# A change to a kernel

A Trainium2 kernel in raw Bass. Each change is traced through the code before it is run; then its result is given, and at the end why.

## The inputs

The reference program's inputs, by name, type and shape:

~~~text
x: float32 [3125, 256]
src: int32 [53125]
dst: int32 [53125]
edge_weight: float32 [53125]
L1_gnn_W_heads: float32 [8, 64, 256]
L1_gnn_b_heads: float32 [8, 64]
L1_gnn_a_heads: float32 [8, 128]
L1_gnn_g_heads: float32 [8, 64]
L1_gnn_beta_heads: float32 [8, 64]
L1_gnn_W_out: float32 [256, 512]
L1_gnn_b_out: float32 [256]
L1_gnn_a_out: float32 [512]
L1_gnn_g_out: float32 [256]
L1_gnn_beta_out: float32 [256]
~~~

## The kernel

This version passes the check below. Parts that the changes do not touch are left out, as marked.

~~~python
import concourse.bass as bass
from concourse import mybir
from contextlib import ExitStack
F32 = mybir.dt.float32
I32 = mybir.dt.int32
BF16 = mybir.dt.bfloat16
FP16 = mybir.dt.float16
U16 = mybir.dt.uint16
ALU = mybir.AluOpType
ACT = mybir.ActivationFunctionType
AX = mybir.AxisListType
P = 128
N = 3125
C = 256
HALF = C // 2
E = 53125
HEADS, D = 8, 64
HD = HEADS * D
T = -(-N // P)
LAST = N - (T - 1) * P
STEP = 12
COLS = -(-E // (P * STEP)) * STEP
FULL = E // COLS
TAIL = E - FULL * COLS
GP = 2
GROUPS = (E + T * (GP * P - 1)) // (GP * P)
CHUNKS = GROUPS * GP
QUAD = 4
QUADS = CHUNKS // QUAD
UNROLL = 4
SLOTS = UNROLL * QUAD
TILE_AT = 2
ROUNDS = CHUNKS // SLOTS
AHEAD = 2
SCATTERED = {"S": 18 * STEP, "D": COLS - (AHEAD + ROUNDS) * STEP}
PLACED = {o: COLS - SCATTERED[o] for o in "SD"}
STATS = 4
RING = 4
W1 = HD + HEADS
W2 = C + 1
PAD_CHUNKS = -(-COLS * (P - FULL) // (2 * P)) * 2
PITCH = CHUNKS + PAD_CHUNKS
REC = 4
BLOCK = 5
EPS = 1e-5
ALPHA = 0.2
assert CHUNKS % SLOTS == 0 and CHUNKS <= 512 and ROUNDS % 2 == 1 and RING * 4 == SLOTS and STEP % RING == 0
assert FULL < P and PITCH * REC % 8 == 0 and min(SCATTERED.values()) >= 2 * STEP
assert T % BLOCK == 0 and PLACED["S"] // STEP > 2 * (T // STATS)
def build(nc, x, src, dst, edge_weight, W_heads, b_heads, a_heads, g_heads, beta_heads,
          W_out, b_out, a_out, g_out, beta_out, out):
    ctx = ExitStack()
    with ctx:
        def sb(name, shape, dt=F32):
            return ctx.enter_context(nc.sbuf_tensor(name, shape, dt))
        def sem(name):
            return ctx.enter_context(nc.semaphore(name))
        ctx.enter_context(nc.allow_non_contiguous_dma(reason="small weight vectors"))
        bank = [ctx.enter_context(nc.psum_tensor(f"bank{i}", [P, 512], F32)) for i in range(8)]
        table_a = nc.dram_tensor("table_a", (T * P, HALF), F32, kind="Internal").ap()
        table_b = nc.dram_tensor("table_b", (T * P, HALF), F32, kind="Internal").ap()
        records = {o: nc.dram_tensor(f"records_{o}", (P * PITCH, REC), F32, kind="Internal").ap() for o in "SD"}
        table_1 = nc.dram_tensor("table_1", (T * P, W1), F32, kind="Internal").ap()
        table_2 = nc.dram_tensor("table_2", (T * P, W2), F32, kind="Internal").ap()
# ... lines 65 to 70 left out
        before = sb("before", [P, P])
# ... lines 72 to 75 left out
        def carve(at, a, b):
            return scratch[:, at:at + a * b].rearrange("p (a b) -> p a b", a=a)
# ... lines 78 to 87 left out
        def row_of(n, width=COLS):
            return scratch2[:, n * COLS:n * COLS + width]
# ... lines 90 to 133 left out
        s_lo = {"S": sb("s_lo_S", [P, CHUNKS])[:, :], "D": by_pool[:, :, 2]}
        s_idx = {"S": sb("s_idx_S", [P, CHUNKS], I32)[:, :], "D": sb("s_idx_D", [P, CHUNKS], I32)[:, :]}
        s_w = {"S": sb("s_w_S", [P, CHUNKS])[:, :], "D": by_pool[:, :, 0]}
# ... lines 137 to 149 left out
        def row_slots(a, n):
            return (rows_near if a < SLOTS // 2 else rows_far)[:, a % (SLOTS // 2):a % (SLOTS // 2) + n, :]
# ... lines 152 to 236 left out
        def beside(k):
            return range(k * STEP // SLOTS, (k + 1) * STEP // SLOTS)
        def tile_numbers(engine, o, at, n):
            return nc.values_load_multi_w_load_instructions(
                group_tile[o][0:1, bass.ds(at, n)], engines=[engine], min_val=0, max_val=T - 1,
                skip_runtime_bounds_check_because="clamped to T - 1 when made")[1]
        block = ctx.enter_context(nc.Block())
        @block.sync
        def _(sp):
# ... lines 246 to 268 left out
            sp.wait_ge(normed, T)
            for table, half in ((table_a, 0), (table_b, 1)):
                sp.dma_start(table.rearrange("(t p) c -> p t c", p=P),
                             work[:, :, half * HALF:(half + 1) * HALF]).then_inc(tab_ab, 16)
            def load_placed(o):
                for u in range(2):
                    sp.wait_ge(scattered[o][u], 16 * STEP * ((SCATTERED[o] // STEP + 1 - u) // 2))
                sp.dma_start(by_pool[:, :, :], records[o].rearrange("(p c) f -> p c f", p=P)[:, 0:CHUNKS, :]).then_inc(q_by_pool, 16)
# ... lines 277 to 292 left out
                sp.wait_ge(final_ready, t + 1)
                sp.dma_start(out[t * P:t * P + n, :], final[0:n, t % 4, :]).then_inc(q_out[t % 4], 16)
            for k in range(4):
                sp.wait_ge(q_out[k], 16 * ((T + 3 - k) // 4))
        @block.gpsimd
        def _(pool):
            nc.gpsimd.iota(iota_i[:, :], pattern=[[1, 512]], base=0, channel_multiplier=0).then_inc(iota_made, 1)
            nc.gpsimd.iota(row_i[:, :], pattern=[[0, 1]], base=0, channel_multiplier=1).then_inc(iota_made, 1)
            nc.gpsimd.memset(xs[:, T - 1, :], 0.0).then_inc(pad_row, 1)
            nc.gpsimd.memset(work[:, :, C:HD], 0.0).then_inc(acc_zeroed, 1)
            def gather(table, to, order, c):
                nc.gpsimd.indirect_dma_start(
                    out=to, out_offset=None, in_=table[:, :],
                    in_offset=bass.IndirectOffsetOnAxis(ap=s_idx[order][:, c:c + 1], axis=0),
                ).then_inc(gathered[c % SLOTS], 16)
            def gather_layer0(phase, order, table):
                for c in range(CHUNKS):
                    pool.wait_ge(chunks_summed, phase * CHUNKS + c + 1)
                    gather(table, rows0[:, c % SLOTS, :], order, c)
            def gather_layer1(o, table, width):
                for c in range(CHUNKS):
                    if c >= SLOTS:
                        pool.wait_ge(msg_ready[o], c + 1 - SLOTS)
                    gather(table, row_slots(c % SLOTS, 1)[:, 0, 0:width], "S", c)
            pool.wait_ge(q_zero, 32)
            def scatter(o, r, u, first, before):
                if not first:
                    pool.wait_ge(scattered[o][u], (r - u) * (8 * STEP))
                nc.gpsimd.tensor_copy(rec_now[:, u, :, :].rearrange("p c f -> p (c f)"),
                                      rec[o][:, bass.ds(r * STEP, STEP), :].rearrange("p c f -> p (c f)")).then_inc(rec_staged, 1)
                nc.gpsimd.tensor_copy(idx_now[:, u, 0:STEP], rec_row[o][:, bass.ds(r * STEP, STEP)]).then_inc(rec_staged, 1)
                pool.wait_ge(rec_staged, r * 2 + (before * 2 + 2))
                pool.nop(nofuse=True)
                for b in range(STEP):
                    nc.gpsimd.indirect_dma_start(
                        out=records[o][:, :], out_offset=bass.IndirectOffsetOnAxis(ap=idx_now[:, u, b:b + 1], axis=0),
                        in_=rec_now[:, u, b, :], in_offset=None).then_inc(scattered[o][u], 16)
            def scatter_all(o, before):
                turns = SCATTERED[o] // STEP
                for u in range(2):
                    scatter(o, u, u, True, before)
                if turns >= 4:
                    with pool.Fori(1, turns // 2) as i:
                        for u in range(2):
                            scatter(o, i * 2 + u, u, False, before)
                if turns % 2:
                    scatter(o, turns - 1, 0, False, before)
                for u in range(2):
                    pool.wait_ge(scattered[o][u], 16 * STEP * ((turns + 1 - u) // 2))
            pool.wait_ge(rec_ready, 1)
            scatter_all("S", 0)
            pool.wait_ge(rec_ready, 2)
            scatter_all("D", SCATTERED["S"] // STEP)
            pool.wait_ge(edges_sorted, 1)
            pool.wait_ge(tab_ab, 32)
            gather_layer0(0, "S", table_a)
            nc.gpsimd.memset(acc["D"], 0.0).then_inc(acc_zeroed, 1)
            pool.wait_ge(edges_sorted, 2)
            gather_layer0(1, "D", table_b)
            def clear(o, t, width):
                pool.wait_ge(featT_psum[o], t + 1)
                nc.gpsimd.memset(work[:, t, 0:width], 0.0).then_inc(acc_cleared, 1)
            for t in range(T):
                clear("1", t, HD)
            pool.wait_ge(tab_1[0], 16 * ((T + 1) // 2))
            pool.wait_ge(tab_1[1], 16 * (T // 2))
            gather_layer1("1", table_1, W1)
            pool.wait_ge(q_gains, 16 * 6)
            for t in range(T):
                pool.wait_ge(head_sum, t + 1)
                y = work[:, t, :].rearrange("p (h d) -> p h d", h=HEADS)
                nc.gpsimd.tensor_tensor(y, y, head_mean[:, t, :].unsqueeze(2).to_broadcast([P, HEADS, D]), ALU.subtract).then_inc(centred, 1)
            LAG = 4
            for t in range(T + LAG):
                if t < T:
                    pool.wait_ge(scaled, t + 1)
                    nc.gpsimd.tensor_tensor(work[:, t, :], work[:, t, :], gh[:, :], ALU.mult).then_inc(gained, 1)
                if t >= LAG:
                    clear("2", t - LAG, C)
            pool.wait_ge(tab_2[0], 16 * ((T + 1) // 2))
            pool.wait_ge(tab_2[1], 16 * (T // 2))
            gather_layer1("2", table_2, W2)
            for t in range(T):
                pool.wait_ge(scaled, T + t + 1)
                nc.gpsimd.tensor_tensor(work[:, t, 0:C], work[:, t, 0:C], betao[:, :], ALU.add).then_inc(offset_added, 1)
        @block.scalar
        def _(act):
            def sort_fields(o, i, before, between=None):
                for k in range(STEP):
                    c, slot = i * STEP + k, k % RING
                    if between and k * STATS % STEP == 0:
                        between(k * STATS // STEP)
                    act.wait_ge(lane_ready, i * STEP + (before + k + 1))
                    for f in range(0 if o == "D" else 1, 3):
                        nc.scalar.activation(oh_w[:, slot, f, :], oh_lane[:, slot, :], ACT.Copy, scale=w_part[:, f, bass.ds(c, 1)])
                    nc.scalar.activation(oh_i2[:, slot, :], oh_lane[:, slot, :], ACT.Copy,
                                         scale=index[o][:, 1, bass.ds(c, 1)]).then_inc(fields_ready, 1)
            def normalise(t):
                nc.scalar.activation(norm[:, bass.ds(t, 1), :].rearrange("p t c -> p (t c)"), xs[:, bass.ds(t, 1), :].rearrange("p t c -> p (t c)"),
                                     ACT.Relu, bias=nbias[:, bass.ds(t, 1)], scale=rstd[:, bass.ds(t, 1)]).then_inc(normed, 1)
            half = T // STATS
            with act.Fori(0, half) as i:
                sort_fields("S", i, 0)
            act.wait_ge(moments_ready, T)
            nc.scalar.activation(rstd[:, :], mv[:, :, 1], ACT.Sqrt, bias=eps[:, :]).then_inc(std_ready, 1)
            act.wait_ge(nb_ready, 1)
            with act.Fori(half, 2 * half) as i:
                sort_fields("S", i, 0, lambda u: normalise(i * STATS + (u - STATS * half)))
            for t in range(STATS * half, T):
                normalise(t)
            with act.Fori(2 * half, PLACED["S"] // STEP) as i:
                sort_fields("S", i, 0)
            with act.Fori(0, AHEAD + ROUNDS) as i:
                sort_fields("D", i, PLACED["S"])
            def evacuate_features(o, t, nk):
                act.wait_ge(featT_psum[o], t + 1)
                if t >= 2:
                    act.wait_ge(dense_psum[o], t - 1)
                nc.scalar.copy(featT[:, t % 2, 0:nk], bank[t % 2][:, 0:nk]).then_inc(featT_ready[o], 1)
            for b in range(1, T // BLOCK + 2):
                if b <= T // BLOCK:
                    act.wait_ge(moments_ready, T + b * BLOCK)
                    nc.scalar.activation(rstd[:, (b - 1) * BLOCK:b * BLOCK], mv[:, (b - 1) * BLOCK:b * BLOCK, 1], ACT.Sqrt,
                                         bias=eps[:, :]).then_inc(std_ready, 1)
                    act.wait_ge(nb_ready, 1 + b)
                for t in range((b - 1) * BLOCK, b * BLOCK):
                    if b <= T // BLOCK:
                        normalise(t)
                    if b >= 2:
                        evacuate_features("1", t - BLOCK, C)
            def attend(o):
                heads = HEADS if o == "1" else 1
                def one_hots(q, u):
                    side = u % 2 * QUAD
                    if not isinstance(q, int) or q >= 2:
                        act.wait_ge(oh_ready[o], q - 1)
                    for k in range(QUAD):
                        last = nc.scalar.activation(off_by[:, side + k, :], iota_f[:, 0:P], ACT.Abs, scale=-1.0,
                                                    bias=s_lo["S"][:, bass.ds(q * QUAD + k, 1)])
                    last.then_inc(off_made[o], 1)
                    act.wait_ge(off_made[o], q + 1)
                    nc.scalar.activation(oh[:, u % UNROLL * QUAD:(u % UNROLL + 1) * QUAD, :], off_by[:, side:side + QUAD, :], ACT.Relu,
                                         scale=-1.0, bias=ones[:, 0:1]).then_inc(oh_ready[o], 1)
                def transposed(q, u):
                    act.wait_ge(ohT_psum[o], q + 1)
                    nc.scalar.activation(ohT[:, u % 2, :], bank[u % 2][:, :], ACT.Copy).then_inc(ohT_ready[o], 1)
                def weights(q, u):
                    act.wait_ge(lrelu_ready[o], q + 1)
                    nc.scalar.activation(e_att[:, u % 2, 0:QUAD * heads], lrelu[:, u % 2, 0:QUAD * heads], ACT.Exp,
                                         scale=-1.0).then_inc(e_ready[o], 1)
                def turn(i):
                    for u in range(UNROLL):
                        q = i * UNROLL + u
                        if not isinstance(i, int) or q + 1 < QUADS:
                            weights(i * UNROLL + (u + 1), u + 1)
                        if not isinstance(i, int) or q + 2 < QUADS:
                            transposed(i * UNROLL + (u + 2), u)
                        if not isinstance(i, int) or q + 3 < QUADS:
                            if not isinstance(i, int) or q >= 1:
                                act.wait_ge(sum_ready[o], i * (2 * UNROLL) + 2 * u)
                            one_hots(i * UNROLL + (u + 3), u + 3)
                act.wait_ge(dense_psum[o], T)
                for q in range(3):
                    one_hots(q, q)
# ... lines 457 to 459 left out
                turn(0)
                for i in range(1, ROUNDS - 1):
                    turn(i)
                turn(ROUNDS - 1)
            def elu_exponential(n, slot, y):
                e = neg_exp[:, slot, 0:y.shape[-1]]
                act.wait_ge(offset_added, n + 1)
                if n >= 2:
                    act.wait_ge(z_done, n - 1)
                nc.scalar.activation(e, y, ACT.Relu, scale=-1.0).then_inc(act_chain, 1)
                act.wait_ge(act_chain, n + 1)
                nc.scalar.activation(e, e, ACT.Exp, scale=-1.0).then_inc(exp_ready, 1)
            attend("1")
            for t in range(T):
                act.wait_ge(centred, t + 1)
                if t >= 4:
                    act.wait_ge(square_used, t - 3)
                nc.scalar.activation(square[:, t % 4, :], work[:, t, :], ACT.Square).then_inc(squared, 1)
            act.wait_ge(square_used, T)
            nc.scalar.activation(head_var[:, :, :], head_var[:, :, :], ACT.Sqrt, bias=eps[:, :], scale=1.0 / D).then_inc(std_ready, 1)
            for t in range(T + 2):
# ... lines 481 to 484 left out
            attend("2")
            act.wait_ge(moments_ready, 3 * T)
            nc.scalar.activation(rstd[:, :], mv[:, :, 1], ACT.Sqrt, bias=eps[:, :]).then_inc(std_ready, 1)
            act.wait_ge(nb_ready, 2 + T // BLOCK)
            for t in range(T + 2):
                if t < T:
                    act.wait_ge(gained, T + t + 1)
                    nc.scalar.activation(work[:, t, 0:C], work[:, t, 0:C], ACT.Copy, scale=rstd[:, t:t + 1]).then_inc(scaled, 1)
                if t >= 2:
                    elu_exponential(T + t - 2, (T + t) % 2, work[:, t - 2, 0:C])
        @block.tensor
        def _(pe):
            def prefix(n):
                pe.wait_ge(counted, T * (n + 1))
                nc.tensor.matmul(bank[6][:, 0:T], before[:, :], count[:, :], start=True, stop=True)
                nc.tensor.matmul(bank[7][:, 0:T], ones[:, 0:P], count[:, :], start=True, stop=True).then_inc(offsets, 1)
                pe.wait_ge(tiles_found, n + 1)
                for j in range(2):
                    last = nc.tensor.matmul(bank[7][0:1, (2 + j) * P:(3 + j) * P], tile_of[:, j:j + 1], ident[:, :],
                                            start=True, stop=True)
                last.then_inc(tiles_in_row, 1)
            pe.wait_ge(consts_made, 1)
            prefix(0)
            pe.wait_ge(q_weights, 16 * 9)
            for k in range(4):
                for m in range(2):
# ... lines 511 to 513 left out
                    b = bank[2 + m // 2][:, (m % 2) * C + k * P:(m % 2) * C + (k + 1) * P]
                    nc.tensor.transpose(b, wo[:, k, m * P:(m + 1) * P], ident[:, :])
            for m in range(2):
                for k in range(4):
                    nc.tensor.matmul(bank[4][:, m * 16:m * 16 + 16], wh[:, k, m * P:(m + 1) * P],
                                     ah[:, k * 16:(k + 1) * 16], start=(k == 0), stop=(k == 3))
            for m in range(4):
                for k in range(2):
                    nc.tensor.matmul(bank[4][:, 32 + 2 * m:34 + 2 * m], wo[:, k, m * P:(m + 1) * P],
                                     ao[:, k:k + 3:2], start=(k == 0), stop=(k == 1))
            for k in range(4):
                nc.tensor.matmul(bank[5][0:1, 0:16], bh_col[:, k:k + 1], ah[:, k * 16:(k + 1) * 16],
                                 start=(k == 0), stop=(k == 3))
            for k in range(2):
                last = nc.tensor.matmul(bank[5][0:1, 16:18], bo_col[:, k:k + 1], ao[:, k:k + 3:2],
                                        start=(k == 0), stop=(k == 1))
            last.then_inc(pe_chain, 1)
            def sort_place(c, slot, start, stop):
                pe.wait_ge(col_ready, c)
                pe.wait_ge(fields_ready, c)
                for f in range(3):
                    nc.tensor.matmul(bank[0][:, 0:CHUNKS], oh_w[:, slot, f, :], oh_chunk[:, slot, :],
                                     start=start and f == 0, stop=stop and f == 2)
                nc.tensor.matmul(bank[1][:, 0:CHUNKS], oh_i1[:, slot, :], oh_chunk[:, slot, :], start=start, stop=stop)
                nc.tensor.matmul(bank[2][:, 0:CHUNKS], oh_i2[:, slot, :], oh_chunk[:, slot, :], start=start, stop=stop).then_inc(col_free, 1)
            def sort_turn(i, columns, before, at_start=False, at_end=False):
                for k in columns:
                    sort_place(i * STEP + (before + k + 1), k % RING, at_start and k == 0, at_end and k == STEP - 1)
            def sum_rows(o, phase, i, k):
                c = i * SLOTS + k
                g = i * (SLOTS // GP) + k // GP
                if k % GP == 0:
                    pe.wait_ge(sum_free[o], g + 1)
                pe.wait_ge(oh_ready[o], c + 1)
                pe.wait_ge(gathered[k], i * 16 + 16 * (phase * ROUNDS + 1))
                b = bank[4 + (k // GP) % 4]
                nc.tensor.matmul(b[:, 0:HALF], oh[:, k, :], rows0[:, k, :], start=(k % GP == 0), stop=False)
                nc.tensor.matmul(b[:, HALF:HALF + 1], oh_count[:, k, :], one_b[:, :], start=False,
                                 stop=(k % GP == GP - 1)).then_inc(chunks_summed, 1)
            pe.wait_ge(w_evac, 1)
            turns = PLACED["S"] // STEP
            sort_turn(0, range(STEP), 0, at_start=True)
            with pe.Fori(1, T // STATS) as i:
                sort_turn(i, range(STEP), 0)
            prefix(1)
            with pe.Fori(T // STATS, turns - 1) as i:
                sort_turn(i, range(STEP), 0)
            sort_turn(turns - 1, range(STEP), 0, at_end=True)
            def round_and_sort(i, at_end=False):
                for k in range(SLOTS):
                    sort_turn(i, beside(k), PLACED["S"] + AHEAD * STEP, at_end=at_end)
                    sum_rows("S", 0, i, k)
            for t in range(AHEAD):
                sort_turn(t, range(STEP), PLACED["S"], at_start=(t == 0))
            with pe.Fori(0, ROUNDS - 1) as i:
                round_and_sort(i)
            round_and_sort(ROUNDS - 1, at_end=True)
            with pe.Fori(0, ROUNDS) as i:
                for k in range(SLOTS):
                    sum_rows("D", 1, i, k)
            def dense(o, nk, width, rhs, rhs_s, b_s, ns, feats_ready, feat):
                for t in range(T + 1):
                    if t < T:
                        feats_ready(t)
                        if t >= 2:
                            pe.wait_ge(featT_ready[o], t - 1)
                        for k in range(nk):
                            last = nc.tensor.transpose(bank[t % 2][:, k * P:(k + 1) * P], feat[:, t, k * P:(k + 1) * P], ident[:, :])
                        last.then_inc(featT_psum[o], 1)
                    if t >= 1:
                        u = t - 1
                        pe.wait_ge(featT_ready[o], u + 1)
                        if u >= 2:
                            pe.wait_ge(dense_dve[o], u - 1)
                        for k in range(nk):
                            last = nc.tensor.matmul(bank[2 + u % 2][:, 0:width], featT[:, u % 2, k * P:(k + 1) * P], rhs[:, k, :],
                                                    start=(k == 0), stop=(k == nk - 1 and rhs_s is not None))
                        if rhs_s is None:
                            last = nc.tensor.matmul(bank[2 + u % 2][:, width - ns:width], ones[0:1, 0:P], b_s[0:1, :], start=False, stop=True)
                        else:
                            nc.tensor.matmul(bank[4 + u % 2][:, 0:ns], ones[0:1, 0:P], b_s[0:1, :], start=True, stop=False)
                            for k in range(nk):
                                last = nc.tensor.matmul(bank[4 + u % 2][:, 0:ns], featT[:, u % 2, k * P:(k + 1) * P], rhs_s[:, k, :],
                                                        start=False, stop=(k == nk - 1))
                        last.then_inc(dense_psum[o], 1)
            def attend(o):
                heads, width, s_src = (HEADS, HD, s_src1) if o == "1" else (1, C, s_src2)
                def transposed(q, u):
                    pe.wait_ge(oh_ready[o], q + 1)
                    for k in range(QUAD):
                        last = nc.tensor.transpose(bank[u % 2][:, k * P:(k + 1) * P], oh[:, u % UNROLL * QUAD + k, :], ident[:, :])
                    last.then_inc(ohT_psum[o], 1)
                def source_scores(q, u, tiles):
                    pe.wait_ge(ohT_ready[o], q + 1)
                    for k in range(QUAD):
                        last = nc.tensor.matmul(bank[2 + u % 2][:, k * heads:(k + 1) * heads], ohT[:, u % 2, k * P:(k + 1) * P],
                                                s_src[:, bass.ds(tiles[k // 2], 1), :].rearrange("p t h -> p (t h)"),
                                                start=True, stop=True)
                    last.then_inc(ssrc_ready[o], 1)
                def sums(q, u):
                    for k in range(QUAD):
                        if k % GP == 0:
                            pe.wait_ge(sum_free[o], q * 2 + (k // GP + 1))
                        pe.wait_ge(msg_ready[o], q * QUAD + (k + 1))
                        mm = nc.tensor.matmul(bank[4 + u % 2 * 2 + k // GP][:, 0:width], oh[:, u * QUAD + k, :],
                                              msg[:, u % 2 * QUAD + k, 0:width], start=(k % GP == 0), stop=(k % GP == GP - 1))
                        if k % GP == GP - 1:
                            mm.then_inc(sum_ready[o], 1)
                def turn(i):
                    n = 2 * UNROLL if not isinstance(i, int) or i < ROUNDS - 1 else 2 * UNROLL - 2
                    tiles = tile_numbers(mybir.EngineType.PE, "S", i * (2 * UNROLL) + (TILE_AT + 2), n)
                    for u in range(UNROLL):
                        q = i * UNROLL + u
                        if not isinstance(i, int) or q + 1 < QUADS:
                            source_scores(i * UNROLL + (u + 1), u + 1, tiles[2 * u:2 * u + 2])
                        if not isinstance(i, int) or q + 2 < QUADS:
                            transposed(i * UNROLL + (u + 2), u + 2)
                        sums(q, u)
                transposed(0, 0)
                transposed(1, 1)
                source_scores(0, 0, tile_numbers(mybir.EngineType.PE, "S", TILE_AT, 2))
                turn(0)
                for i in range(1, ROUNDS - 1):
                    turn(i)
                turn(ROUNDS - 1)
            dense("1", 2, HD, whT, ahT, bah, 2 * HEADS, lambda t: pe.wait_ge(normed, T + t + 1), norm)
            pe.wait_ge(dense_dve["1"], T)
            attend("1")
            dense("2", 4, C + 2, woT, None, bao, 2, lambda t: pe.wait_ge(z_done, t + 1), work)
            pe.wait_ge(dense_dve["2"], T)
            attend("2")
        @block.vector
        def _(dve):
            v = nc.vector
            linked = [0]
            def link(ins):
                linked[0] += 1
                ins.then_inc(dve_chain, 1)
                dve.wait_ge(dve_chain, linked[0])
# ... lines 653 to 677 left out
            def tile_statistics(t):
                v.bn_stats(stats[:, bass.ds(t, 1), :].rearrange("p t c -> p (t c)"),
                           xs[:, bass.ds(t, 1), :].rearrange("p t c -> p (t c)")).then_inc(stats_ready, 1)
            def tile_moments(t, before):
                dve.wait_ge(stats_ready, t + (before + 1))
                v.bn_aggr(mv[:, t, :], stats[:, t, :]).then_inc(moments_ready, 1)
            def scales(n, a, b):
                dve.wait_ge(std_ready, n + 1)
                link(v.reciprocal(rstd[:, a:b], rstd[:, a:b]))
                v.scalar_tensor_tensor(out=nbias[:, a:b], in0=mv[:, a:b, 0], scalar=-1.0, in1=rstd[:, a:b],
                                       op0=ALU.mult, op1=ALU.mult).then_inc(nb_ready, 1)
            def at_t(a, t):
                return a[:, bass.ds(t, 1), :].rearrange("p t c -> p (t c)")
            def split_key(key):
                link(v.tensor_scalar(lo_i[:, :], key, P - 1, None, ALU.bitwise_and))
                link(v.tensor_copy(key_lo[:, :], lo_i[:, :]))
                link(v.tensor_scalar(lo_i[:, :], key, 7, None, ALU.logical_shift_right))
                link(v.tensor_copy(tile_f[:, :], lo_i[:, :]))
            def count_tile(t):
                v.tensor_scalar(at_t(in_tile, t), tile_f[:, :], iota_f[:, bass.ds(t, 1)], 0.0, ALU.is_equal, ALU.add,
                                accum_out=count[:, bass.ds(t, 1)]).then_inc(counted, 1)
            def rank_tile(t, side, before):
                mask = at_t(in_tile, t)
                if not isinstance(t, int):
                    v.tensor_copy(mask_now[:, side, :], mask)
                    mask = mask_now[:, side, :]
                v.tensor_tensor_scan(rank[:, side, :], ones[:, :], at_t(in_tile, t), first[:, bass.ds(t, 1)],
                                     ALU.mult, ALU.add).then_inc(ranked, 1)
                dve.wait_ge(ranked, t + (before + 1))
                if not isinstance(t, int):
                    dve.nop(nofuse=True)
                return v.copy_predicated(pos[:, :], mask.bitcast(U16), rank[:, side, :])
            def first_positions(n):
                dve.wait_ge(offsets, n + 1)
                link(v.tensor_scalar(cap[:, :], bank[7][:, 0:T], float(GP * P - 1), None, ALU.add))
                link(v.tensor_copy(cap_i[:, :], cap[:, :]))
                link(v.tensor_scalar(cap_i[:, :], cap_i[:, :], 8, None, ALU.logical_shift_right))
                link(v.tensor_copy(cap[:, :], cap_i[:, :]))
                link(v.tensor_tensor_scan(cap_sum[:, :], ones[:, 0:T], cap[:, :], 0.0, ALU.mult, ALU.add))
                link(v.tensor_sub(first[:, :], cap_sum[:, :], cap[:, :]))
                link(v.scalar_tensor_tensor(out=first[:, :], in0=first[:, :], scalar=float(GP * P), in1=bank[6][:, 0:T],
                                            op0=ALU.mult, op1=ALU.add))
                for j in range(2):
                    last = v.tensor_scalar(pos[:, 0:T], cap_sum[:, :], group_no[:, j:j + 1], 0.0, ALU.is_le, ALU.add,
                                           accum_out=tile_of[:, j:j + 1])
                    link(last)
                v.tensor_scalar(tile_of[:, :], tile_of[:, :], float(T - 1), None, ALU.min).then_inc(tiles_found, 1)
                link(v.tensor_scalar(pos[:, :], iota_f[:, 0:COLS], pad_at[:, :], None, ALU.add))
            def chunks_and_lanes(o, n, last):
                link(last)
                link(v.tensor_scalar(pos[:, :], pos[:, :], -1.0, None, ALU.add))
                link(v.tensor_copy(pos_i[:, :], pos[:, :]))
                link(v.tensor_scalar(lo_i[:, :], pos_i[:, :], P - 1, None, ALU.bitwise_and))
                link(v.tensor_copy(lane[o], lo_i[:, :]))
                link(v.tensor_scalar(lo_i[:, :], pos_i[:, :], 7, None, ALU.logical_shift_right))
                link(v.tensor_copy(chunk[o], lo_i[:, :]))
                dve.wait_ge(tiles_in_row, n + 1)
                v.tensor_copy(group_tile[o][0:1, TILE_AT:], bank[7][0:1, 2 * P:2 * P + GROUPS])
            def make_records(o, other):
                at = PLACED[o]
                v.tensor_copy(rec[o][:, :, 0], nat_w[:, at:COLS])
                v.tensor_copy(rec[o][:, :, 1], other[:, at:COLS])
                v.tensor_scalar(rec[o][:, :, 2], key_lo[:, at:COLS], 1.0, None, ALU.add)
                v.memset(rec[o][:, :, 3], 0.0)
                link(v.scalar_tensor_tensor(out=pos[:, at:COLS], in0=lane[o][:, at:COLS], scalar=float(PITCH), in1=chunk[o][:, at:COLS],
                                            op0=ALU.mult, op1=ALU.add))
                v.tensor_copy(rec_row[o], pos[:, at:COLS]).then_inc(rec_ready, 1)
            def weight_parts():
                link(v.tensor_copy(w_b[:, :], nat_w[:, :]))
                link(v.tensor_copy(w_part[:, 0, :], w_b[:, :]))
                link(v.tensor_sub(tile_f[:, :], nat_w[:, :], w_part[:, 0, :]))
                link(v.tensor_copy(w_b[:, :], tile_f[:, :]))
                link(v.tensor_copy(w_part[:, 1, :], w_b[:, :]))
                link(v.tensor_sub(w_part[:, 2, :], tile_f[:, :], w_part[:, 1, :]))
            def index_fields(o, other):
                link(v.tensor_scalar(lo_i[:, :], other, 1, None, ALU.logical_shift_right))
                link(v.tensor_copy(index[o][:, 0, :], lo_i[:, :]))
                link(v.tensor_scalar(lo_i[:, :], other, 1, None, ALU.bitwise_and))
                link(v.tensor_copy(index[o][:, 1, :], lo_i[:, :]))
                link(v.scalar_tensor_tensor(out=index[o][:, 1, :], in0=index[o][:, 1, :], scalar=float(P), in1=key_lo,
                                            op0=ALU.mult, op1=ALU.add))
                link(v.tensor_scalar(index[o][:, 1, :], index[o][:, 1, :], 1.0, None, ALU.add))
            def sort_column(o, c, slot, before):
                dve.wait_ge(col_free, c + (before + 1))
                at = lane[o][:, bass.ds(c, 1)]
                v.tensor_scalar(oh_lane[:, slot, :], iota_lane[:, :], at, None, ALU.is_equal).then_inc(lane_ready, 1)
                v.tensor_scalar(oh_chunk[:, slot, :], iota_chunk[:, :], chunk[o][:, bass.ds(c, 1)], None, ALU.is_equal)
                if o == "S":
                    v.tensor_scalar(oh_w[:, slot, 0, :], iota_lane[:, :], at, w_part[:, 0, bass.ds(c, 1)], ALU.is_equal, ALU.mult)
                v.tensor_scalar(oh_i1[:, slot, :], iota_lane[:, :], at, index[o][:, 0, bass.ds(c, 1)], ALU.is_equal,
                                ALU.mult).then_inc(col_ready, 1)
            def merge(o, n, columns):
                dve.wait_ge(col_free, RING + columns)
                dve.wait_ge(q_by_pool, 16 * (n + 1))
                link(v.tensor_scalar(s_node[:, :], bank[2][:, 0:CHUNKS], -1.0, None, ALU.add))
                link(v.tensor_scalar(s_odd[:, :], s_node[:, :], float(P), None, ALU.is_ge))
                link(v.scalar_tensor_tensor(out=s_node[:, :], in0=s_odd[:, :], scalar=-float(P), in1=s_node[:, :],
                                            op0=ALU.mult, op1=ALU.add))
                link(v.tensor_tensor(s_lo[o], s_node[:, :], by_pool[:, :, 2], ALU.add))
                link(v.scalar_tensor_tensor(out=s_node[:, :], in0=bank[1][:, 0:CHUNKS], scalar=2.0, in1=s_odd[:, :],
                                            op0=ALU.mult, op1=ALU.add))
                v.tensor_tensor(s_idx[o], s_node[:, :], by_pool[:, :, 1], ALU.add)
                link(v.tensor_tensor(s_w[o], bank[0][:, 0:CHUNKS], by_pool[:, :, 0], ALU.add))
                dve.sem_inc(edges_sorted, 1)
            def weighted_one_hot(o, phase, i, k):
                c = i * SLOTS + k
                dve.wait_ge(chunks_summed, c + (phase * CHUNKS + 1))
                v.tensor_scalar(oh_count[:, k, :], iota_lane[:, :], s_lo[o][:, bass.ds(c, 1)], None, ALU.is_equal)
                v.tensor_scalar(oh[:, k, :], iota_f[:, 0:P], s_lo[o][:, bass.ds(c, 1)], s_w[o][:, bass.ds(c, 1)],
                                ALU.is_equal, ALU.mult).then_inc(oh_ready[o], 1)
            def add_group(o, acc, tile, g, psum, banks):
                dve.wait_ge(sum_free[o], g + banks)
                a = acc[:, bass.ds(tile, 1), :].rearrange("p t c -> p (t c)")
                v.tensor_add(a, a, psum).then_inc(sum_free[o], 1)
            def layer0(o, phase):
                def add(i, j, tile):
                    g = i * (SLOTS // GP) + j
                    dve.wait_ge(chunks_summed, i * SLOTS + (SLOTS + phase * CHUNKS + GP * j + GP))
                    add_group(o, acc[o], tile, g, bank[4 + j % 4][:, 0:HALF + 1], 4)
                def turn(i):
                    tiles = tile_numbers(mybir.EngineType.DVE, o, i * (SLOTS // GP) + (TILE_AT - 2), SLOTS // GP)
                    for k in range(SLOTS):
                        if o == "S":
                            for c in beside(k):
                                sort_column("D", i * STEP + (AHEAD * STEP + c), c % RING, PLACED["S"])
                        weighted_one_hot(o, phase, i, k)
                        j = k // GP
                        if k % GP == GP - 1 and (j >= 2 or not isinstance(i, int)):
                            add(i, j - 2, tiles[j])
                turn(0)
                with dve.Fori(1, ROUNDS) as i:
                    turn(i)
                tiles = tile_numbers(mybir.EngineType.DVE, o, TILE_AT + GROUPS - 2, 2)
                for j in range(2):
                    add(ROUNDS - 1, SLOTS // GP - 2 + j, tiles[j])
                dve.wait_ge(sum_free[o], GROUPS + 4)
            def degrees(o):
                link(v.tensor_scalar(rdeg[:, :, :], acc[o][:, :, HALF:HALF + 1], 1.0, None, ALU.max))
                link(v.reciprocal(rdeg[:, :, :], rdeg[:, :, :]))
            def add_means(o, half, a, b):
                mean = acc[o][:, a:b, 0:HALF]
                link(v.tensor_tensor(mean, mean, rdeg[:, a:b, :].to_broadcast([P, b - a, HALF]), ALU.mult))
                link(v.tensor_tensor(half[:, a:b, :], half[:, a:b, :], mean, ALU.add))
            dve.wait_ge(q_edges, 96)
            split_key(nat["src"])
            for t in range(T):
                count_tile(t)
            first_positions(0)
            for t in range(T):
                last = rank_tile(t, t % 2, 0)
            chunks_and_lanes("S", 0, last)
            make_records("S", nat["dst"])
            index_fields("S", nat["dst"])
            weight_parts()
            split_key(nat["dst"])
            dve.wait_ge(pe_chain, 1)
            for m in range(2):
                v.tensor_copy(whT[:, m, :], bank[m][:, :])
                v.tensor_copy(woT[:, 2 * m:2 * m + 2, 0:C], bank[2 + m][:, :].rearrange("p (k c) -> p k c", k=2))
            v.tensor_copy(ahT[:, :, :].rearrange("p k c -> p (k c)"), bank[4][:, 0:32])
            v.tensor_copy(woT[:, :, C:C + 2], bank[4][:, 32:40].rearrange("p (k c) -> p k c", c=2))
            v.tensor_copy(bah[0:1, :], bank[5][0:1, 0:16])
            v.tensor_copy(bao[0:1, :], bank[5][0:1, 16:18]).then_inc(w_evac, 1)
            dve.wait_ge(q_x, 32)
            def sort_by_source(i, between=None):
                for k in range(STEP):
                    if between and k * STATS % STEP == 0:
                        between(k * STATS // STEP)
                    sort_column("S", i * STEP + k, k % RING, 0)
            half = T // STATS
            with dve.Fori(0, half) as i:
                def count_and_sum(u):
                    tile_statistics(i * STATS + u)
                    count_tile(i * STATS + u)
                sort_by_source(i, count_and_sum)
            for t in range(STATS * half, T):
                tile_statistics(t)
                count_tile(t)
            for t in range(T):
                tile_moments(t, 0)
            scales(0, 0, T)
            first_positions(1)
            with dve.Fori(half, 2 * half) as i:
                sort_by_source(i, lambda u: rank_tile(i * STATS + (u - STATS * half), u % 2, T))
            for t in range(STATS * half, T):
                last = rank_tile(t, t % 2, T)
            chunks_and_lanes("D", 1, last)
            make_records("D", nat["src"])
            index_fields("D", nat["src"])
            with dve.Fori(2 * half, PLACED["S"] // STEP) as i:
                sort_by_source(i)
            merge("S", 0, PLACED["S"])
            with dve.Fori(0, AHEAD) as i:
                for k in range(STEP):
                    sort_column("D", i * STEP + k, k % RING, PLACED["S"])
            dve.wait_ge(acc_zeroed, 1)
            layer0("S", 0)
            merge("D", 1, PLACED["S"] + PLACED["D"])
            degrees("S")
            add_means("S", xs[:, :, 0:HALF], 0, T)
            dve.wait_ge(acc_zeroed, 2)
            layer0("D", 1)
            degrees("D")
            def dense(o, width, ns, s_src, landed, t):
                dve.wait_ge(dense_psum[o], t + 1)
                if t >= 2:
                    dve.wait_ge(landed[t % 2], 16 * (t // 2))
                v.tensor_tensor(stage[:, t % 2, 0:width], bank[2 + t % 2][:, 0:width], bias[o], ALU.add)
                s = bank[4 + t % 2][:, 0:2 * ns] if o == "1" else bank[2 + t % 2][:, width:width + 2]
                v.tensor_copy(s_src[:, t, :], s[:, 0:ns])
                v.tensor_copy(stage[:, t % 2, width:width + ns], s[:, ns:2 * ns]).then_inc(dense_dve[o], 1)
            dve.wait_ge(q_gains, 16 * 6)
            for b in range(T // BLOCK + 2):
                if 1 <= b <= T // BLOCK:
                    scales(b, (b - 1) * BLOCK, b * BLOCK)
                if b < T // BLOCK:
                    add_means("D", xs[:, :, HALF:C], b * BLOCK, (b + 1) * BLOCK)
                for t in range(b * BLOCK, (b + 1) * BLOCK):
                    if b < T // BLOCK:
                        tile_statistics(t)
                    if b >= 2:
                        dense("1", HD, HEADS, s_src1, tab_1, t - 2 * BLOCK)
                if b < T // BLOCK:
                    for t in range(b * BLOCK, (b + 1) * BLOCK):
                        tile_moments(t, T)
            def attend(o):
                heads, width = (HEADS, HD) if o == "1" else (1, C)
                acc = work[:, :, 0:width]
                dve.sem_inc(sum_free[o], 4)
                def scores(i, q, u):
                    n = QUAD * heads
                    dve.wait_ge(ssrc_ready[o], q + 1)
                    for k in range(QUAD):
                        b = u % UNROLL * QUAD + k
                        dve.wait_ge(gathered[b], i * 16 + 16 * ((1 + int(o)) * ROUNDS + 1 + u // UNROLL))
                    v.tensor_tensor(score[:, u % 2, 0:n].rearrange("p (k h) -> p k h", h=heads),
                                    bank[2 + u % 2][:, 0:n].rearrange("p (k h) -> p k h", h=heads),
                                    row_slots(u % UNROLL * QUAD, QUAD)[:, :, width:width + heads], ALU.add).then_inc(z_ready[o], 1)
                    dve.wait_ge(z_ready[o], q + 1)
                    v.scalar_tensor_tensor(out=lrelu[:, u % 2, 0:n], in0=score[:, u % 2, 0:n], scalar=ALPHA,
                                           in1=score[:, u % 2, 0:n], op0=ALU.mult, op1=ALU.max).then_inc(lrelu_ready[o], 1)
                def messages(q, u):
                    dve.wait_ge(e_ready[o], q + 1)
                    for k in range(QUAD):
                        row = row_slots(u * QUAD + k, 1)[:, 0, 0:width]
                        e, m = e_att[:, u % 2, k * heads:(k + 1) * heads], msg[:, u % 2 * QUAD + k, 0:width]
                        if heads == 1:
                            ins = v.tensor_scalar(m, row, e, None, ALU.mult)
                        else:
                            ins = v.tensor_tensor(m.rearrange("p (h d) -> p h d", h=heads),
                                                  row.rearrange("p (h d) -> p h d", h=heads),
                                                  e.unsqueeze(2).to_broadcast([P, heads, D]), ALU.mult)
                        ins.then_inc(msg_ready[o], 1)
                def add_groups(q, u, tiles):
                    for j in range(2):
                        dve.wait_ge(sum_ready[o], q * 2 + (j + 1))
                        add_group(o, acc, tiles[j], q * 2 + j, bank[4 + u % 2 * 2 + j][:, 0:width], 4)
                def turn(i):
                    tiles = tile_numbers(mybir.EngineType.DVE, "S", i * (2 * UNROLL) + (TILE_AT - 2), 2 * UNROLL)
                    for u in range(UNROLL):
                        q, static = i * UNROLL + u, isinstance(i, int)
                        messages(q, u)
                        if not static or q + 1 < QUADS:
                            scores(i, i * UNROLL + (u + 1), u + 1)
                        if not static or q >= 1:
                            add_groups(i * UNROLL + (u - 1), u - 1, tiles[2 * u:2 * u + 2])
                scores(0, 0, 0)
                turn(0)
                for i in range(1, ROUNDS - 1):
                    turn(i)
                turn(ROUNDS - 1)
                add_groups(QUADS - 1, UNROLL - 1, tile_numbers(mybir.EngineType.DVE, "S", TILE_AT + GROUPS - 2, 2))
            dve.wait_ge(acc_cleared, T)
            attend("1")
            dve.wait_ge(sum_free["1"], GROUPS + 4)
            def per_head(a):
                return a.rearrange("p (h d) -> p h d", h=HEADS)
            LAG = 3
# ... lines 956 to 965 left out
            def elu(n, slot, y):
                dve.wait_ge(exp_ready, n + 1)
                return v.scalar_tensor_tensor(out=y, in0=neg_exp[:, slot, 0:y.shape[-1]], scalar=-1.0, in1=y, op0=ALU.add, op1=ALU.max)
# ... lines 969 to 982 left out
            def finish(t):
                y = work[:, t, 0:C]
                elu(T + t, (T + t) % 2, y).then_inc(z_done, 1)
                dve.wait_ge(z_done, T + t + 1)
                if t >= 4:
                    dve.wait_ge(q_out[t % 4], 16 * (t // 4))
                v.tensor_tensor(final[:, t % 4, :], y, xs[:, t, :], ALU.add).then_inc(final_ready, 1)
# ... lines 990 to 1004 left out
_INS = ["x", "src", "dst", "edge_weight", "L1_gnn_W_heads", "L1_gnn_b_heads", "L1_gnn_a_heads", "L1_gnn_g_heads",
        "L1_gnn_beta_heads", "L1_gnn_W_out", "L1_gnn_b_out", "L1_gnn_a_out", "L1_gnn_g_out", "L1_gnn_beta_out"]
def kernel(**inputs):
    import numpy as _np
    import concourse.bacc as _bacc
    from concourse import mybir as _mybir
    from concourse.bass_utils import run_bass_kernel_spmd as _run
    nc = _bacc.Bacc("TRN2", target_bir_lowering=False, num_devices=1)
    arrays, args = {}, []
    for name in _INS:
        a = _np.ascontiguousarray(inputs[name])
        arrays[f"in_{name}"] = a
        args.append(nc.dram_tensor(f"in_{name}", a.shape, _mybir.dt.from_np(a.dtype), kind="ExternalInput").ap())
    args.append(nc.dram_tensor("out_x", (N, C), _mybir.dt.float32, kind="ExternalOutput").ap())
# ... lines 1019 to 1021 left out
~~~

## The check

Each version is built for the chip and then run in the instruction-level simulator with its race detector on. The run must end, and the outputs must be finite and agree with the reference within bounds. A version can fail by a data race, a semaphore race, a deadlock, NaN or inf, wrong values, a read of memory that it has not written, or a refusal by the build. The simulator fills memory that was never written with NaN and refuses most reads of bytes that still belong to an earlier tile.

## Change 1, to the kernel above

~~~diff
--- before.py
+++ after.py
@@ -332,7 +332,7 @@
                 for u in range(2):
                     scatter(o, u, u, True, before)
                 if turns >= 4:
-                    with pool.Fori(1, turns // 2) as i:
+                    for i in range(1, turns // 2):
                         for u in range(2):
                             scatter(o, i * 2 + u, u, False, before)
                 if turns % 2:
@@ -391,18 +391,18 @@
                 nc.scalar.activation(norm[:, bass.ds(t, 1), :].rearrange("p t c -> p (t c)"), xs[:, bass.ds(t, 1), :].rearrange("p t c -> p (t c)"),
                                      ACT.Relu, bias=nbias[:, bass.ds(t, 1)], scale=rstd[:, bass.ds(t, 1)]).then_inc(normed, 1)
             half = T // STATS
-            with act.Fori(0, half) as i:
+            for i in range(0, half):
                 sort_fields("S", i, 0)
             act.wait_ge(moments_ready, T)
             nc.scalar.activation(rstd[:, :], mv[:, :, 1], ACT.Sqrt, bias=eps[:, :]).then_inc(std_ready, 1)
             act.wait_ge(nb_ready, 1)
-            with act.Fori(half, 2 * half) as i:
+            for i in range(half, 2 * half):
                 sort_fields("S", i, 0, lambda u: normalise(i * STATS + (u - STATS * half)))
             for t in range(STATS * half, T):
                 normalise(t)
-            with act.Fori(2 * half, PLACED["S"] // STEP) as i:
+            for i in range(2 * half, PLACED["S"] // STEP):
                 sort_fields("S", i, 0)
-            with act.Fori(0, AHEAD + ROUNDS) as i:
+            for i in range(0, AHEAD + ROUNDS):
                 sort_fields("D", i, PLACED["S"])
             def evacuate_features(o, t, nk):
                 act.wait_ge(featT_psum[o], t + 1)
@@ -553,10 +553,10 @@
             pe.wait_ge(w_evac, 1)
             turns = PLACED["S"] // STEP
             sort_turn(0, range(STEP), 0, at_start=True)
-            with pe.Fori(1, T // STATS) as i:
+            for i in range(1, T // STATS):
                 sort_turn(i, range(STEP), 0)
             prefix(1)
-            with pe.Fori(T // STATS, turns - 1) as i:
+            for i in range(T // STATS, turns - 1):
                 sort_turn(i, range(STEP), 0)
             sort_turn(turns - 1, range(STEP), 0, at_end=True)
             def round_and_sort(i, at_end=False):
@@ -565,10 +565,10 @@
                     sum_rows("S", 0, i, k)
             for t in range(AHEAD):
                 sort_turn(t, range(STEP), PLACED["S"], at_start=(t == 0))
-            with pe.Fori(0, ROUNDS - 1) as i:
+            for i in range(0, ROUNDS - 1):
                 round_and_sort(i)
             round_and_sort(ROUNDS - 1, at_end=True)
-            with pe.Fori(0, ROUNDS) as i:
+            for i in range(0, ROUNDS):
                 for k in range(SLOTS):
                     sum_rows("D", 1, i, k)
             def dense(o, nk, width, rhs, rhs_s, b_s, ns, feats_ready, feat):
@@ -802,10 +802,10 @@
                                 sort_column("D", i * STEP + (AHEAD * STEP + c), c % RING, PLACED["S"])
                         weighted_one_hot(o, phase, i, k)
                         j = k // GP
-                        if k % GP == GP - 1 and (j >= 2 or not isinstance(i, int)):
+                        if k % GP == GP - 1 and (j >= 2 or i > 0):
                             add(i, j - 2, tiles[j])
                 turn(0)
-                with dve.Fori(1, ROUNDS) as i:
+                for i in range(1, ROUNDS):
                     turn(i)
                 tiles = tile_numbers(mybir.EngineType.DVE, o, TILE_AT + GROUPS - 2, 2)
                 for j in range(2):
@@ -845,7 +845,7 @@
                         between(k * STATS // STEP)
                     sort_column("S", i * STEP + k, k % RING, 0)
             half = T // STATS
-            with dve.Fori(0, half) as i:
+            for i in range(0, half):
                 def count_and_sum(u):
                     tile_statistics(i * STATS + u)
                     count_tile(i * STATS + u)
@@ -857,17 +857,17 @@
                 tile_moments(t, 0)
             scales(0, 0, T)
             first_positions(1)
-            with dve.Fori(half, 2 * half) as i:
+            for i in range(half, 2 * half):
                 sort_by_source(i, lambda u: rank_tile(i * STATS + (u - STATS * half), u % 2, T))
             for t in range(STATS * half, T):
                 last = rank_tile(t, t % 2, T)
             chunks_and_lanes("D", 1, last)
             make_records("D", nat["src"])
             index_fields("D", nat["src"])
-            with dve.Fori(2 * half, PLACED["S"] // STEP) as i:
+            for i in range(2 * half, PLACED["S"] // STEP):
                 sort_by_source(i)
             merge("S", 0, PLACED["S"])
-            with dve.Fori(0, AHEAD) as i:
+            for i in range(0, AHEAD):
                 for k in range(STEP):
                     sort_column("D", i * STEP + k, k % RING, PLACED["S"])
             dve.wait_ge(acc_zeroed, 1)
~~~

### Trace

1. The diff, hunk by hunk.
 - Pool: `scatter_all`'s `Fori(1, turns // 2)` becomes a Python loop. It touches `rec_now`, `idx_now`, `rec_staged` and `scattered`.
 - Scalar: four `sort_fields` loops become Python loops, one of them calling `normalise`. They touch `oh_w`, `oh_i2`, `lane_ready`, `fields_ready` and `normed`.
 - Tensor, first hunk: the two loops around `prefix(1)`. They touch banks 0 to 2 and `col_ready`, `col_free`.
 - Tensor, second hunk: the `round_and_sort` loop, on banks 0 to 2 and 4 to 7, `col_ready`, `fields_ready`, `col_free` and `chunks_summed`, and the phase-1 `sum_rows` loop, on banks 4 to 7 and `chunks_summed`.
 - Vector, `layer0`: the `not isinstance(i, int)` test becomes `i > 0`, and the loop is unrolled.
 - Vector, sorting: four more loops, which touch `in_tile`, `rank`, `pos`, `mask_now`, `stats` and the sort slots.

2. Constants. T = 25 and COLS = 35 * 12 = 420. GROUPS = (53125 + 25 * 255) // 256 = 232, CHUNKS = 464, ROUNDS = 29. SCATTERED is S 216 and D 420 - 31 * 12 = 48. PLACED is S 204 and D 372. `half` = 6.

3. Scatter trips. For S, turns = 18: r = 0, 1 are static, then i = 1..8 gives r = 2..17, with no odd remainder. For D, turns = 4: i = 1 gives r = 2, 3. At r = 2, u = 0 the wait is `(r - u) * (8 * STEP)` = 192, which is the 12 DMAs of turn 0 times 16. At r = 17, u = 1 it is 1536 = 8 turns * 192. `rec_staged` at r = 17 waits for 36, and 18 turns times two copies gives 36. For D, `before` = 18, so r = 0 waits for 38. Do the overwrites of `rec_now` stay behind the DMA reads? The wait on `scattered` stands before both copies, and it needs the full total of that side, so every earlier DMA of the side has finished. `pool.nop(nofuse=True)` remains.

4. Scalar trips. Loops cover i = 0..5, 6..11, 12..16, so 17 * 12 = 204 columns, equal to PLACED S. D covers 31 * 12 = 372. The wait `i * STEP + (before + k + 1)` is 1 first, 144 at i = 11, k = 11, 204 at the end of S, and 576 at D's last. The `between` lambda captures a Python `i` now; could it bind late? `between(k * STATS // STEP)` is called inside the same `sort_fields` call, so it sees the current i. At i = 6 it gives t = 0..3, at i = 11 t = 20..23, and t = 24 follows. `between` fires at k = 0, 3, 6, 9.

5. Tensor trips, first part. `sort_turn(0, ...)` opens with `at_start=True`; i = 1..5, then `prefix(1)`, then 6..15, then turn 16 with `at_end`. Does `prefix(1)` keep its place? Yes: it follows six turns (72 columns), the same point at which Vector leaves its first loop. Vector's `first_positions(1)` waits for `offsets` 2; Tensor needs `counted` >= 50, produced by 24 tiles in the loop and one static. The 72 columns were already emitted by Vector before that, so nothing circles. Start flags: `at_start and k == 0` is False for every unrolled trip, so the groups in banks 0 to 2 are not reopened.

6. Tensor, second part. `round_and_sort(i)` for i = 0..27, then 28 with `at_end=True`. `beside(k)` covers the 12 columns over k = 0..15: k = 0 gives none, k = 1 gives column 0, k = 15 gives column 11. In the last round column 11 closes the group. Totals: AHEAD 24 + 348 = 372. `gathered[k]` waits: S at i = 0 is 16, at i = 28 is 464; D at i = 28 is 448 + 16 * 30 = 928 = 58 * 16. Correct.

7. `layer0` condition. For `turn(0)` both old and new tests reduce to j >= 2. For i = 1..28, previously a register, `not isinstance` was true; now `i > 0` is true. So every j adds. At i = 1, j = 0: `add(1, -2, tiles[0])` has g = 6, and bank 4 + (-2 % 4) = 6. Tensor wrote group 6 at k = 12, bank 4 + 6 % 4 = 6. Its wait is 16 + 16 - 4 + 2 = 30. The initial credit of SLOTS is implied by `weighted_one_hot`'s wait of c + 1, so 30 means 14 chunks summed, which is group 6 complete. `sum_free` waits g + 4 = 10. The tile list starts at 8 + 0, and index TILE_AT + 6 = 8 holds group 6. Last: `add(28, ...)` covers groups 222..229 in the turn, and the tail adds 230 and 231. Final `sum_free` is 236.

8. Does another `isinstance` change meaning? `rank_tile` has two. With a static t the mask copy into `mask_now` disappears, and so does `dve.nop(nofuse=True)`. The mask is then `at_t(in_tile, t)` itself. Who wrote it? `count_tile(t)` in the earlier loop and the static t = 24. Between it and the first scan stand the linked operations of `scales` and `first_positions(1)`, each waiting for its own completion on `dve_chain`. The Trainium skill page on VectorE says a same-engine read after write needs more than the drain; those semaphore waits supply it. `rank` to `copy_predicated` is covered by `dve.wait_ge(ranked, t + (before + 1))`: t = 0, before = 25 waits for 26, t = 23 waits for 49, t = 24 for 50. The wait survives the removed nop.

9. Is the direct mask legal, and can `in_tile` or `rank` be overwritten early? The first pass, `for t in range(T): rank_tile(t, t % 2, 0)`, already sends integer t through this branch with the same tensors, so `bitcast(U16)` on it builds. Side u % 2 with u = 0..3 equals t % 2 because 4i is even. The scan for t + 2 writes the side read by the predicated copy of t; VectorE is strict FIFO, and between them lies `ranked` for t + 1, whose scan is issued after that copy. `in_tile` is not rewritten in the ranking loop. `chunks_and_lanes` links `last`, the final copy into `pos`.

10. Did a loop body contain `link`, whose Python counter unrolling would alter? `sort_column`, `rank_tile`, `count_tile`, `tile_statistics`, `weighted_one_hot` and `add` contain none. Counts of `dve_chain` are unchanged.

11. Vector sort totals: 6 + 6 + 5 turns = 204, then AHEAD 24, then 29 * 12. At i = 1, c = 0 in D the `col_free` wait is 12 + 24 + 0 + 205 = 241. Ring reuse at distance four is unchanged.

12. Could unrolling exhaust registers? `tile_numbers` yields eight values per turn, now 29 turns in each phase. `attend` in the printed code already calls it for integer turns 0..28 with eight values on Vector and on Tensor, and values die within a turn. No added tensor takes space. More instructions only lengthen the streams; executed work hardly changes. Buffer declarations at lines 72 to 133 are left out, but no new name is used.

13. Weighing. No wait or increment is lost, every range matches its old one, and the altered condition selects the same adds. The riskiest new access is `copy_predicated` reading `in_tile` directly in the second ranking; the linked operations before it and the `ranked` wait close it. What remains is a builder limit on stream length or registers, for which no printed line speaks. The forecast is that the version passes.

Verdict before the run: it passes the check (chance of passing: 93 in 100).

### Result

The version passed the check. It also gave the right result on a Trainium2 chip.

## Why change 1 passed

A near version deadlocked:

~~~text
DeadlockException: Deadlock detected!
simulate(): machine quiescent with 17 timeline(s) still parked — deadlock:
  core 0 I-1305: parked on SemWait { wait: SyncWait { sync_type: semaphore, id: 157, ant_name: Some("chunks_summed"), wait_mode: sem_ge_imm, wait_value: Some(37), wait_reg: None }, receive_overhead_ns: 8 }
  core 0 I-16696: parked on SemWait { wait: SyncWait { sync_type: semaphore, id: 164, ant_name: Some("sum_free_S"), wait_mode: sem_ge_imm, wait_value: Some(11), wait_reg: None }, receive_overhead_ns: 12 }
[cut]
~~~

From that version to this one:

~~~diff
--- before.py
+++ after.py
@@ -803,5 +803,5 @@
                         weighted_one_hot(o, phase, i, k)
                         j = k // GP
-                        if k % GP == GP - 1 and (j >= 2 or not isinstance(i, int)):
+                        if k % GP == GP - 1 and (j >= 2 or i > 0):
                             add(i, j - 2, tiles[j])
                 turn(0)
~~~

The easiest place to break was `add` in `layer0`. Once `i` is a Python integer, the old test `not isinstance(i, int)` is false on every turn, so `j >= 2` alone decides. The groups that a turn leaves over, collected at `j` = 0 and 1 of the next turn, would then never be added. The line `(j >= 2 or i > 0)` skips only turn 0's two empty places.

The near version shows the loss. Turn 0 adds groups 0 to 5. With a starting credit of 4 (inferred from `g + banks`, its line is left out) `sum_free_S` reaches 10. Groups 6 and 7 are skipped. Tensor, at group 10, waits for g + 1 = 11, the printed `wait_value`. By then chunks 0 to 19 are summed; with the credit of 16, `chunks_summed` is 36, and the printed wait for 37 is likely Pool's gather of chunk 36. Vector, likely in the cut part, waits for 12 at group 8. Nobody can raise the count.

In the passing version each turn from 1 to 28 adds eight groups, and the tail adds 230 and 231, giving 236. The rule comes from the code; the message confirms it. `rank_tile` also loses its mask copy and nop, but keeps the `ranked` wait.

The trace in hindsight. The forecast was right. Step 7 decided it: it showed that `i > 0` adds groups 6 and 7 in turn 1, the two that the near version drops. Step 12 is false where it says `attend` uses integer turns "0..28 with eight values on Vector and on Tensor": Tensor's `n` is 2 * UNROLL - 2 = 6 at turn 28. The chunk credit of 16 was inferred, its line being left out; the message's pair of 11 and 37 fits it. Step 13's doubt about registers or stream length rested on no printed line; the build accepted the version, and the chip run gave the right result.

To carry over. When a hardware loop is unrolled into a Python loop, check every `isinstance(i, int)` test inside its body: work that was meant for all later turns can silently vanish, and with it the semaphore increments that another engine waits for.
